# A change to a kernel

A Trainium2 kernel in Tile. Each change is traced through the code before it is run; then its result is given, and at the end why.

## The kernel

This version passes the check below. Parts that the changes do not touch are left out, as marked.

~~~python
import math
from contextlib import ExitStack
import numpy as np
import concourse.bass as bass
import concourse.tile as tile
from concourse import mybir
from concourse.masks import make_identity
F32 = mybir.dt.float32
F16 = mybir.dt.float16
BF16 = mybir.dt.bfloat16
I32 = mybir.dt.int32
U8 = mybir.dt.uint8
FP8 = mybir.dt.float8e4
AF = mybir.ActivationFunctionType
ALU = mybir.AluOpType
AX = mybir.AxisListType
P = 128
B = 2
T = 128
D = 256
S = 2048
NCH = 16
NEG = -1e30
RND = 1.5 * 2.0**23
SIZE = {F32: 4, I32: 4, mybir.dt.uint32: 4, F16: 2, BF16: 2, U8: 1}
SLOTS = ((64, 48), (512, 8), (1024, 14), (2048, 10), (4096, 13))
NE, NP = 4, 8
PACE = {}
def bc(ap, axis, n):
    ap = ap.unsqueeze(axis)
    shape = list(ap.shape)
    shape[axis] = n
    return ap.to_broadcast(shape)
class Net:
    def __init__(self, tc, ctx, I):
        self.tc, self.nc, self.I = tc, tc.nc, I
        nc = self.nc
        self.c = ctx.enter_context(tc.tile_pool(name="cst", bufs=1))
        self.s = ctx.enter_context(tc.tile_pool(name="wrk", bufs=1))
        self.pp = ctx.enter_context(tc.tile_pool(name="psm", bufs=1, space=bass.MemoryType.PSUM))
        self.dr = ctx.enter_context(tc.tile_pool(name="drm", bufs=1, space=bass.MemoryType.DRAM))
        self.n = 0
        self.cx, self.kv, self.streams, self.done, self.busy = {}, {}, {}, set(), False
        self.idf = self.const("idf", [P, P], F32)
        make_identity(nc, self.idf)
# ... lines 46 to 51 left out
        nc.gpsimd.memset(self.ones, 1.0)
        self.b14 = self.const("b14", [P, 1], F32)
        nc.gpsimd.memset(self.b14, 10.0 * math.log(2.0))
        self.oneb = self.const("oneb", [P, P], BF16)
        nc.gpsimd.memset(self.oneb, 1.0)
        self.iota = self.const("iota", [P, 32], F32)
        nc.gpsimd.iota(self.iota, [[1, 32]], base=0, channel_multiplier=0, allow_small_or_imprecise_dtypes=True)
# ... lines 59 to 74 left out
    def name(self, s):
        self.n += 1
        return f"{s}_{self.n}"
    def const(self, tag, shape, dt):
        return self.c.tile(shape, dt, tag=tag, name=tag)
    def t(self, tag, shape, dt=F32, bufs=1):
        n = SIZE[dt]
        for k in shape[1:]:
            n *= k
        size, num = next((s, k) for s, k in SLOTS if n <= s)
        return self.s.tile([P] + list(shape[1:]), dt, tag=f"s{size}", name=self.name(tag), bufs=num)[: shape[0]]
    def x_tile(self, b):
        return self.c.tile([P, D], F32, tag=f"x{b}", name=self.name("x"), bufs=2)
    def ps(self, shape=(P, 512), dt=F32):
        tag, k = (("xs", 3), ("bg", 2))[self.th[2]]
        return self.pp.tile(list(shape), dt, tag=tag, name=self.name(tag), bufs=k)
    def acc(self, shape):
        tag = ("xav", "bav")[self.th[2]]
        return self.pp.tile(list(shape), F32, tag=tag, name=self.name(tag), bufs=1)
    def mm(self, out, lhsT, rhs, start, stop):
        self.nc.tensor.matmul(out, lhsT, rhs, start=start, stop=stop)
    def mm3(self, out, lh, ll, rh, rl, start, stop):
        self.mm(out, lh, rh, start, False)
        self.mm(out, lh, rl, False, False)
        self.mm(out, ll, rh, False, stop)
    def tr(self, out, in_):
        n = in_.shape[0]
        self.nc.tensor.transpose(out, in_, self.ident[in_.dtype][:n, :n])
    def split(self, src, hi, lo, scale=None, hi_eng="act", lo_eng="dve"):
        nc = self.nc
        if hi_eng == "act":
            if scale is None:
                nc.scalar.copy(hi, src)
            else:
                nc.scalar.mul(hi, src, scale)
        elif scale is None:
            nc.vector.tensor_copy(hi, src)
        else:
            nc.vector.tensor_scalar(hi, src, scale, None, ALU.mult)
        if scale is not None:
            nc.vector.scalar_tensor_tensor(lo, src, scale, hi, ALU.mult, ALU.subtract)
        elif lo_eng == "pool":
            nc.gpsimd.tensor_tensor(lo, src, hi, ALU.subtract)
        else:
            nc.vector.tensor_tensor(lo, src, hi, ALU.subtract)
    def load(self, tag, name, shape, dt=F32, bufs=1, src=None):
        t = self.t(tag, shape, dt, bufs)
        self.nc.sync.dma_start(t, self.I[name] if src is None else src)
        return t
    def rstd(self, out, var, eps, scale=1.0, tag="rs"):
        nc = self.nc
        n, p = var.shape[-1], var.shape[0]
        h = self.t(f"{tag}h{n}", [P, n], bufs=2)[:p]
        t = self.t(f"{tag}t{n}", [P, n], bufs=2)[:p]
        r = self.t(f"{tag}r{n}", [P, n], bufs=2)[:p]
        nc.vector.tensor_scalar(h, var, 0.5 * scale, 0.5 * eps, ALU.mult, ALU.add)
        ti, ri = t.bitcast(I32), r.bitcast(I32)
        nc.vector.tensor_scalar(ti, h.bitcast(I32), 1, None, ALU.arith_shift_right)
        nc.vector.tensor_scalar(ri, ti, -1.0, float(0x5F3759DF - (1 << 22) - (1 << 31)), ALU.mult, ALU.add)
        for k in range(3):
            if n == 1:
                nc.vector.scalar_tensor_tensor(t, r, h, r, ALU.mult, ALU.mult)
            else:
                nc.vector.tensor_tensor(t, r, r, ALU.mult)
                nc.vector.tensor_tensor(t, t, h, ALU.mult)
            nc.vector.scalar_tensor_tensor(out if k == 2 else r, t, 1.5, r, ALU.subtract, ALU.mult)
    def ln(self, out, x, b, eps=1e-5):
        nc = self.nc
        st = self.t("lnst", [P, 6])
        mv = self.t("lnmv", [P, 2])
        r = self.t("lnr", [P, 1])
        nc.vector.bn_stats(st, x)
        nc.vector.bn_aggr(mv, st)
        self.rstd(r, mv[:, 1:2], eps)
        nc.vector.tensor_scalar(out, x, mv[:, 0:1], r, ALU.subtract, ALU.mult)
    def xnorm(self, x, b):
        xn = self.t("xn", [P, D], bufs=2)
        self.ln(xn, x, b)
        return xn
    def transT(self, src, b, n=2):
        ps = self.ps([P, n, T])
        for k in range(n):
            self.tr(ps[:, k], src[:, k * P : (k + 1) * P])
        return ps
    def xT32(self, xn, b):
        ps = self.transT(xn, b)
        o = self.t("xT", [P, 2, T], bufs=2)
        self.nc.scalar.copy(o, ps)
        return o
    def xT16(self, xn, b):
        ps = self.transT(xn, b)
        h = self.t("xTh", [P, 2, T], F16, bufs=2)
        l = self.t("xTl", [P, 2, T], F16, bufs=2)
        self.split(ps, h, l)
        return h, l
    def prep_ctx(self, b):
        nc = self.nc
        idx = self.t("idx", [P, NCH])
        nc.gpsimd.iota(idx, [[1, NCH]], base=0, channel_multiplier=NCH, allow_small_or_imprecise_dtypes=True)
        I = self.I
        m8 = self.load("m8", "", [P, NCH], U8, src=I["maskN"][b])
        cn = [self.load("cn", "", [P, 8, P], src=I["ctxN"][b][:, 8 * k : 8 * k + 8]) for k in range(2)]
        hs = [slice(1024 * k, 1024 * k + 1024) for k in range(2)]
        mr = [self.load("mr", "", [P, 1024], U8, src=I["maskR"][b : b + 1, h].to_broadcast([P, 1024])) for h in hs]
        cT = [self.load("cT", "", [P, 1024], src=I["ctxT"][b][:, h]) for h in hs]
        mf = self.t("mf", [P, NCH])
        nc.vector.tensor_copy(mf, m8)
        key = self.t("key", [P, NCH])
        nc.vector.memset(key, 1e6)
        nc.vector.copy_predicated(key, m8, idx)
        mn = self.t("mn", [P, 1])
        nc.vector.tensor_reduce(mn, key, AX.X, ALU.min)
        ps = self.ps()
        self.tr(ps[:1, :P], mn)
        m1 = self.t("m1", [1, 1])
        nc.vector.tensor_reduce(m1, ps[:1, :P], AX.X, ALU.min)
        self.mm(ps[:, 256:257], self.ones[:1, :], m1, True, True)
        oh = self.t("oh", [P, NCH])
        nc.vector.tensor_scalar(oh, idx, ps[:, 256:257], None, ALU.is_equal)
        pr = self.ps()
        for j in range(NCH):
            self.mm(pr[:, 0:1], cn[j // 8][:, j % 8], oh[:, j : j + 1], j == 0, j == NCH - 1)
        row = self.t("row", [P, 1])
        nc.vector.tensor_copy(row, pr[:, 0:1])
        h = self.const(f"cTh{b}", [P, S], F16)
        l = self.const(f"cTl{b}", [P, S], F16)
        ah = self.const(f"cah{b}", [P, NCH, P + 1], F16)
        al = self.const(f"cal{b}", [P, NCH, P], F16)
        for k in range(2):
            cs = self.t("cs", [P, 1024])
            nc.vector.tensor_copy(cs, row.to_broadcast([P, 1024]))
            nc.vector.copy_predicated(cs, mr[k], cT[k])
            self.split(cs, h[:, hs[k]], l[:, hs[k]], lo_eng="pool")
        yield 8
        for k in range(2):
            js = slice(8 * k, 8 * k + 8)
            nc.vector.tensor_tensor(cn[k], cn[k], bc(mf[:, js], 2, P), ALU.mult)
            self.split(cn[k], ah[:, js, :P], al[:, js], lo_eng="pool")
        nc.vector.tensor_copy(ah[:, :, P], mf)
        self.cx[b] = h, l, ah, al
        self.done.add(f"ctx{b}")
        yield 4
    def wait(self, key):
        while key not in self.done:
            yield 1
    def xattn(self, b, x, L):
        nc = self.nc
        cTh, cTl, cah, cal = self.cx[b]
        I = self.I
        xT = self.xT32(self.xnorm(x, b), b)
        sc = 1.0 / math.sqrt(128.0)
        st = [dict() for _ in range(8)]
        xg = lambda sh: self.pp.tile(sh, F32, tag="xg", name=self.name("xg"), bufs=1)
        xt = lambda tag, sh, dt=F32, k=1: self.s.tile(sh, dt, tag=tag, name=self.name(tag), bufs=k)
        ya = xt("xya", [P, D], F32, 2)
        def wload(g):
            s = st[g]
            s["wq"] = xt("xwq", [P, 2, D], F32, 2)
            nc.sync.dma_start(s["wq"], I[f"{L}_Wq"][:, :, g * D : (g + 1) * D])
            s["wk"] = xt("xwk", [P, P], F32, 2)
            nc.sync.dma_start(s["wk"], I[f"{L}_WkT"][:, g])
        def wload2(g):
            s = st[g]
            s["wv"] = xt("xwv", [P, P], F32, 2)
            nc.sync.dma_start(s["wv"], I[f"{L}_Wv"][:, g])
            s["wo"] = xt("xwo", [P, 2, D], F32, 2)
            nc.sync.dma_start(s["wo"], I[f"{L}_Wo"][:, 2 * g : 2 * g + 2])
        def qproj(g):
            s = st[g]
            wq = s.pop("wq")
            pq = xg([P, 2, T])
            for i in range(2):
                for c in range(2):
                    self.mm(pq[:, i], wq[:, c, i * P : (i + 1) * P], xT[:, c], c == 0, c == 1)
            q = xt("xq", [P, 2 * T], F32, 2)
            nc.scalar.copy(q, pq.rearrange("p a t -> p (a t)"))
            s["q32"] = q
        def qk(g):
            s = st[g]
            pq = xg([P, 2 * T])
            self.mm(pq, s.pop("wk"), s.pop("q32"), True, True)
            qh = xt("xqh", [P, 2 * T], F16, 3)
            ql = xt("xql", [P, 2 * T], F16, 3)
            self.split(pq, qh, ql)
            s["q"] = qh, ql
        def maxes(g, k):
            s = st[g]
            if k == 0:
                s["mx"] = xt("xmx", [P, 2, 4], F32, 2)
            for i in range(2):
                pt = self.ps()
                self.mm(pt, s["q"][0][:, i * T : (i + 1) * T], cTh[:, 512 * k : 512 * k + 512], True, True)
                nc.vector.tensor_reduce(s["mx"][:, i, k : k + 1], pt, AX.X, ALU.max)
        def mrow(g):
            m = xt("xm", [P, 2], F32, 2)
            nc.vector.tensor_reduce(m, st[g].pop("mx"), AX.X, ALU.max, negate=True)
            hl = xt("xmh", [P, 2, 2], BF16, 2)
            nc.vector.tensor_copy(hl[:, :, 0], m)
            nc.vector.tensor_tensor(hl[:, :, 1], m, hl[:, :, 0], ALU.subtract)
            pm = self.pp.tile([P, 2, T], BF16, tag="xg", name=self.name("xg"), bufs=1)
            for i in range(2):
                self.tr(pm[:2, i], hl[:, i])
            row = xt("xrow", [P, 2, T], BF16, 2)
            nc.vector.tensor_copy(row[:2], pm[:2])
            st[g]["row"] = row[:2].rearrange("p a t -> p (a t)")
            st[g]["P"] = []
        def expo(g, pc):
            qh, ql = st[g]["q"]
            ex = xt("xE", [P, 4, 2 * T], F32, NE)
            for a in range(2):
                pt = self.ps([P, 2, 2 * T])
                for k in range(2):
                    j = 4 * pc + 2 * a + k
                    self.mm(pt[:, k], self.oneb[:2], st[g]["row"], True, False)
                    self.mm3(pt[:, k], cTh[:, j * P : (j + 1) * P], cTl[:, j * P : (j + 1) * P], qh, ql, False, True)
                nc.scalar.activation(ex[:, 2 * a : 2 * a + 2], pt, AF.Exp, bias=self.b14, scale=sc)
            hl = xt("xP", [P, 2, 4, 2 * T], F16, NP)
            ph, pl = hl[:, 0], hl[:, 1]
            self.split(ex, ph, pl, hi_eng="act" if pc % 2 else "dve", lo_eng="pool")
            st[g]["P"].append((ph, pl))
        def av(g, k):
            Pp = st[g]["P"]
            if k == 0:
                st[g]["pa"] = self.pp.tile([P, 2, P + 1], F32, tag="xav", name=self.name("xav"), bufs=1)
            pa = st[g]["pa"]
            i = k // 2
            for j in range(8 * (k % 2), 8 * (k % 2) + 8):
                ph, pl = (z[:, j % 4, i * T : (i + 1) * T] for z in Pp[j // 4])
                self.mm(pa[:, i], ph, cah[:, j], j == 0, False)
                self.mm(pa[:, i, :P], ph, cal[:, j], False, False)
                self.mm(pa[:, i], pl, cah[:, j], False, j == NCH - 1)
            if k < 3:
                return
            rs = xt("xrs", [P, 2, 1], F32, 2)
            nc.vector.tensor_scalar(rs, pa[:, :, P : P + 1], 1e-30, None, ALU.max)
            nc.vector.reciprocal(rs, rs)
            o = xt("xo", [P, 2, P], F32, 1)
            for i in range(2):
                nc.vector.tensor_scalar(o[:, i], pa[:, i, :P], rs[:, i], None, ALU.mult)
            st[g] = {"o": o, "wv": st[g].get("wv"), "wo": st[g].get("wo")}
        def otr(g):
            o = st[g].pop("o")
            po = xg([P, 2, T])
            for i in range(2):
                self.tr(po[:, i], o[:, i])
            oc = xt("xoc", [P, 2 * T], F32, 1)
            nc.scalar.copy(oc, po.rearrange("p a t -> p (a t)"))
            st[g]["oc"] = oc
        def vproj(g):
            pv = xg([P, 2, T])
            self.mm(pv.rearrange("p a t -> p (a t)"), st[g].pop("wv"), st[g].pop("oc"), True, True)
            OT = xt("xOT", [P, 2, T], F32, 1)
            nc.scalar.copy(OT, pv)
            st[g]["OT"] = OT
        def oproj(g):
            OT, wo = st[g].pop("OT"), st[g].pop("wo")
            py = xg([P, D])
            for i in range(2):
                self.mm(py, OT[:, i], wo[:, i], i == 0, i == 1)
            out = self.x_tile(b) if g == 7 else ya
            nc.vector.tensor_tensor(out, py, ya if g else x, ALU.add)
            return out
        ok = lambda g: 0 <= g < 8
        for g in range(2):
            wload(g)
            qproj(g)
            qk(g)
        for k in range(4):
            maxes(0, k)
        yield 8
        for tau in range(40):
            g, k = divmod(tau, 4)
            if k == 0:
                if ok(g + 2):
                    wload(g + 2)
                if ok(g - 1):
                    wload2(g - 1)
                if ok(g):
                    mrow(g)
            if ok(g):
                expo(g, k)
            if k == 0 and ok(g + 2):
                qproj(g + 2)
            if k == 2 and ok(g + 2):
                qk(g + 2)
            if ok(g + 1):
                maxes(g + 1, k)
            e = tau - 5
            if ok(e // 4):
                av(e // 4, e % 4)
            if ok(g - 2):
                if k == 1:
                    otr(g - 2)
                elif k == 2:
                    vproj(g - 2)
                elif k == 3:
                    xo = oproj(g - 2)
            if tau == 28:
                self.busy = False
                self.done.add("first")
            yield 3.9
        yield 2
        return xo
    def softplus(self, out, z, tag):
        nc = self.nc
        sh = list(z.shape)
        e, s, s2, p = (self.t(f"{tag}{k}", sh) for k in range(4))
        nc.vector.scalar_tensor_tensor(e, z, -1.0, z, ALU.mult, ALU.max)
        nc.scalar.activation(e, e, AF.Exp, scale=-1.0)
        nc.vector.tensor_scalar(s, e, 2.0, None, ALU.add)
        nc.vector.reciprocal(s, s)
        nc.vector.tensor_tensor(s, s, e, ALU.mult)
        nc.vector.tensor_tensor(s2, s, s, ALU.mult)
        nc.vector.tensor_scalar(p, s2, 1.0 / 13, None, ALU.mult)
        for k in (11, 9, 7, 5, 3):
            nc.vector.scalar_tensor_tensor(p, p, 1.0 / k, s2, ALU.add, ALU.mult)
        nc.vector.scalar_tensor_tensor(p, p, 1.0, s, ALU.add, ALU.mult)
        nc.vector.tensor_scalar(e, z, 0.0, None, ALU.max)
        nc.vector.scalar_tensor_tensor(out, p, 2.0, e, ALU.mult, ALU.add)
    def mamba(self, b, x):
        nc = self.nc
        t = lambda tag, sh, dt=F32: self.t(f"ma_{tag}", sh, dt)
        I = self.I
        vec = self.load("ma_vec", "L0a_vec", [P, 2, 19])
# ... lines 399 to 404 left out
        A = t("A", [P, 2, 16])
        nc.vector.tensor_scalar(A, vec[:, :, 3:], 88.7, None, ALU.min)
        nc.scalar.activation(A, A, AF.Exp)
        dm = t("dm", [P, 2, 16])
        nc.vector.reciprocal(dm, A)
        nc.vector.tensor_scalar(dm, dm, 200.0, None, ALU.mult)
        nc.vector.tensor_scalar(A, A, -1.0, None, ALU.mult)
        sel = t("sel", [64, 32], F16)
        nc.vector.tensor_tensor(sel, self.idf[:64, :32], self.idf[:64, 32:64], ALU.add)
        xn = self.xnorm(x, b)
        xT = self.xT32(xn, b)
        yield 5
        ps = self.ps([P, 4, T])
        for n in range(4):
            for c in range(2):
                self.mm(ps[:, n], Win[:, c, n * P : (n + 1) * P], xT[:, c], c == 0, c == 1)
        xcp = t("xcp", [P, 2, T + 3])
        nc.vector.memset(xcp[:, :, 0:3], 0.0)
        nc.scalar.copy(xcp[:, :, 3:], ps[:, 0:2])
        sr = t("sr", [P, 2, T])
        th = t("th", [P, 2, T])
        nc.scalar.activation(th, ps[:, 2:4], AF.Tanh, scale=0.5)
        nc.vector.scalar_tensor_tensor(sr, th, 1.0, ps[:, 2:4], ALU.add, ALU.mult)
        yield 4
        pc = self.ps([P, 2, T])
        for o in range(2):
            for c in range(2):
                for k in range(4):
                    self.mm(pc[:, o], conv[c][:, k, o * P : (o + 1) * P], xcp[:, c, k : k + T],
                            c == 0 and k == 0, c == 1 and k == 3)
        xs = t("xs", [P, 2, T])
        nc.vector.tensor_tensor(xs, pc, bc(cb, 2, T), ALU.add)
        th2 = t("th2", [P, 2, T])
        u = t("u", [P, 2, T])
        nc.scalar.activation(th2, xs, AF.Tanh, scale=0.5)
        nc.vector.tensor_scalar(u, xs, 0.5, None, ALU.mult)
        nc.vector.scalar_tensor_tensor(u, th2, 1.0, u, ALU.add, ALU.mult)
# ... lines 442 to 447 left out
        dl = t("dl", [P, T])
        nc.scalar.copy(dl, pd[:, 0])
        bch = t("bch", [64, T], F16)
        nc.vector.tensor_copy(bch, pd[:64, 1])
        nc.vector.tensor_tensor(bch[32:64], pd[32:64, 1], bch[32:64], ALU.subtract)
        pe = self.ps([P, 2, T])
        for o in range(2):
# ... lines 455 to 463 left out
        def bcast(n0):
            pb = self.ps([P, 4, T])
            for k in range(4):
                self.mm(pb[:, k], sel[:, n0 + k : n0 + k + 1].to_broadcast([64, P]), bch, True, True)
            return pb
        f = lambda a: a.rearrange("p n t -> p (n t)")
        for o in range(2):
            for half in range(2):
# ... lines 472 to 492 left out
        po = self.ps([P, D])
# ... lines 494 to 497 left out
        xo = self.x_tile(b)
# ... lines 499 to 530 left out
        nc.vector.tensor_reduce(am, src, AX.X, ALU.max, apply_absolute_value=True)
        nc.vector.tensor_scalar(am, am, 1e-5, None, ALU.max)
        sc = self.t(f"{tag}sc", [P, 1])
# ... lines 534 to 541 left out
    def bitffn(self, b, x):
# ... lines 543 to 545 left out
        pt = self.ps([P, 2, T], BF16)
# ... lines 547 to 549 left out
        nc.scalar.copy(qT, pt)
        yield from self.wait("bit")
        w = self.bw
        nc.vector.tensor_tensor(am, am, w["mw1"], ALU.mult)
# ... lines 554 to 566 left out
        pt = self.ps([P, 8, T], BF16)
# ... lines 568 to 572 left out
        py = self.ps([P, D])
# ... lines 574 to 576 left out
        xo = self.x_tile(b)
# ... lines 578 to 580 left out
    def gelu2(self, out, h, h2):
        nc = self.nc
        nc.vector.tensor_scalar(h2, h2, 0.044715, 1.0, ALU.mult, ALU.add)
        nc.vector.tensor_tensor(h2, h2, h, ALU.mult)
        nc.scalar.activation(h2, h2, AF.Tanh, scale=0.7978845608028654)
        nc.vector.scalar_tensor_tensor(out, h2, 1.0, h, ALU.add, ALU.mult)
    def center(self, w, n):
        nc = self.nc
        p = w.shape[0]
        g = w.rearrange("p (h d) -> p h d", d=16)
        m = self.t("ctr", [P, n], bufs=2)[:p]
        nc.vector.tensor_reduce(m, g, AX.X, ALU.add)
        nc.vector.tensor_scalar(m, m, 1.0 / 16, None, ALU.mult)
        nc.vector.tensor_tensor(g, g, bc(m, 2, 16), ALU.subtract)
    def ln16(self, k, g, bt, tag):
        nc = self.nc
        p = k.shape[0]
        k3 = k.rearrange("p (h d) -> p h d", d=16)
        sq = self.t(f"{tag}sq", [P, D])[:p]
        nc.scalar.activation(sq, k, AF.Square)
        v = self.t(f"{tag}v", [P, 16])[:p]
        nc.vector.tensor_reduce(v, sq.rearrange("p (h d) -> p h d", d=16), AX.X, ALU.add)
        self.rstd(v, v, 1e-6, 1.0 / 16)
        nc.vector.tensor_tensor(k3, k3, bc(v, 2, 16), ALU.mult)
        nc.vector.tensor_tensor(k3, k3, bc(g[:p], 1, 16), ALU.mult)
        nc.vector.tensor_tensor(k3, k3, bc(bt[:p], 1, 16), ALU.add)
    def prep_x1(self):
        nc = self.nc
        I = self.I
# ... lines 610 to 616 left out
        self.split(wt, wh, wl, scale=256.0, hi_eng="dve")
        self.xw = self.dr.tile([P, 3, D], F32, tag="x1w", name="x1w")
        for b in range(B):
            KS = self.dr.tile([8, P, S], F16, tag=f"x1k{b}", name=f"x1k{b}")
            VS = self.dr.tile([8, P, NCH, 34], F32, tag=f"x1v{b}", name=f"x1v{b}")
            DS = self.dr.tile([P, 2, 2, 8, 16], F32, tag=f"x1d{b}", name=f"x1d{b}")
            KR = KS.rearrange("r (i k e) s -> k (r i) e s", i=2, k=4)
            nc.sync.dma_start(KR[3], I["ones16"].to_broadcast([16, 16, S]))
            V = [self.t("x1_V", [P, 4, 4, 34]) for _ in range(2)]
            for v in V:
                nc.vector.memset(v.rearrange("p r j (i e) -> p (r j i) e", e=17)[:, :, 16:17], 1.0)
            for a in range(4):
# ... lines 629 to 632 left out
                K = self.t("x1_K", [P, 4, D])
# ... lines 634 to 686 left out
            KD = self.t("x1_KD", [P, 2, 2, 8, 16])
# ... lines 688 to 698 left out
    def prep_sa(self):
        nc = self.nc
        self.sw = self.dr.tile([2, P, 3, D], F32, tag="saw", name="saw")
        for i, k in enumerate("qk"):
            w = self.t("sa_w", [P, 3, D])
            nc.sync.dma_start(w[:, :2], self.I[f"L2a_{k}"])
            nc.sync.dma_start(w[:, 2], self.I["L2a_vec"][:, D * i : D * i + D].to_broadcast([P, D]))
            self.center(w.rearrange("p c d -> p (c d)"), 48)
            nc.sync.dma_start(self.sw[i], w)
            yield 4
        self.done.add("sa")
    def x1(self, b, x):
        nc = self.nc
        I = self.I
        M = P - 1
# ... lines 714 to 721 left out
        xT = self.xT32(xn, b)
        yield 6
        yield from self.wait(f"x1{b}")
        KSd, VSd, DSd = self.kv[b]
        Wq = self.load("x1_Wq", "", [P, 3, D], src=self.xw)
        KD = self.load("x1_KD", "", [P, 2, 2, 8, 16], src=DSd)
        KD, VD = KD[:, 0], KD[:, 1]
        pq = self.ps([P, D])
# ... lines 730 to 737 left out
        nc.vector.tensor_tensor(qa, q3, bc(w["kb"], 1, 16), ALU.mult)
        nc.vector.tensor_reduce(qb, qa, AX.X, ALU.add)
        nc.vector.tensor_tensor(qa, q3, bc(w["kw"], 1, 16), ALU.mult)
        QS = t("QS", [P, 16, 64], F16)
# ... lines 742 to 747 left out
        QB = t("QB", [P, 8, 2, T], F16)
# ... lines 749 to 751 left out
        def stackq(r0, n):
            pt = self.ps([P, n, T], F16)
            for r in range(n):
                self.tr(pt[:, r], QS[:, 2 * (r0 + r) : 2 * (r0 + r) + 2].rearrange("p a e -> p (a e)"))
            nc.vector.tensor_copy(QB[0:64, r0 : r0 + n, 0], pt[0:64])
            nc.scalar.copy(QB[64:128, r0 : r0 + n, 1], pt[64:128])
        stackq(0, 8)
        pt = self.transT(q, b)
# ... lines 760 to 768 left out
        nc.scalar.activation(ed, ed, AF.Exp, scale=0.25)
# ... lines 770 to 772 left out
        pt = self.transT(ed.rearrange("p h k -> p (h k)"), b)
        eT = t("eT", [P, 2, T])
        nc.scalar.copy(eT, pt)
        po = self.ps([P, D])
# ... lines 777 to 781 left out
        mx = t("mx", [P, 16, 4])
        m = t("m", [P, 16])
        ks = {}
        V = {}
        def maxima(r, a):
            if a == 0:
                ks[r] = t("KS", [P, NCH, P], F16)
                nc.sync.dma_start(ks[r].rearrange("p j s -> p (j s)"), KSd[r])
            i, a = divmod(a, 4)
            pt = self.ps([P, 4, P])
            self.mm(pt[:, :, :M], QB[:, r, i], ks[r][:, 4 * a : 4 * a + 4, :M], True, True)
            nc.vector.tensor_reduce(mx[:, 2 * r + i, a : a + 1], pt[:, :, :M], AX.XY, ALU.max)
        def setmax(r):
            h = slice(2 * r, 2 * r + 2)
            nc.vector.tensor_reduce(m[:, h], mx[:, h], AX.X, ALU.max, negate=True)
            nc.vector.tensor_copy(QS[:, h, 50], m[:, h])
            nc.vector.tensor_tensor(QS[:, h, 51], m[:, h], QS[:, h, 50], ALU.subtract)
            stackq(r, 1)
        OT = []
# ... lines 801 to 844 left out
        py = self.ps([P, D])
        for c in range(2):
            self.mm(py, oT[:, c], Wo[:, c], c == 0, c == 1)
        xo = self.x_tile(b)
# ... lines 849 to 852 left out
    def causal(self, b, x):
# ... lines 854 to 856 left out
        wo = self.load("ca_o", "L1a_o", [P, 2, D])
# ... lines 858 to 864 left out
        xT = self.xT32(xa, b)
        yield 6
        pq = self.ps([P, 4, T])
# ... lines 868 to 870 left out
        qk = t("qk", [P, 4, T])
        nc.scalar.copy(qk, pq)
        pv = self.ps([P, D])
# ... lines 874 to 877 left out
        pc = self.ps([P, T])
# ... lines 879 to 887 left out
        nc.scalar.activation(e, e, AF.Exp, bias=m, scale=1.0 / 16, accum_out=s)
        nc.vector.reciprocal(s, s)
        pt = self.transT(e, b, 1)
# ... lines 891 to 893 left out
        po = self.ps([P, D])
# ... lines 895 to 899 left out
        py = self.ps([P, D])
        for c in range(2):
            self.mm(py, oT[:, c], wo[:, c], c == 0, c == 1)
        xo = self.x_tile(b)
        nc.vector.tensor_tensor(xo, py, xn, ALU.add)
        yield 6
        return xo
    def dequant(self, W, c, a, sc, q):
        nc = self.nc
        n = 512 // q
# ... lines 910 to 922 left out
    def prep_fp4(self):
        nc = self.nc
        I = self.I
        self.fw = {k: self.dr.tile([4, P, 2, 2, 512], F16, tag=f"fw_{k}", name=f"fw_{k}") for k in "gud"}
        for blk in range(4):
            for k in "gud":
# ... lines 929 to 939 left out
                W = self.t("fp_W", [P, 2, 2, 512], F16)
# ... lines 941 to 944 left out
    def fp4ffn(self, b, x):
        nc = self.nc
        xn = self.xnorm(x, b)
        pt = self.ps([P, 2, T])
# ... lines 949 to 953 left out
        self.split(pt, xh, xl)
        yield from self.wait("fp4")
        py = self.acc([P, D])
        for n in range(0, 16, 4):
            W = {k: self.load("fp_W", "", [P, 2, 2, 512], F16, src=self.fw[k][n // 4]) for k in "gud"}
# ... lines 959 to 981 left out
        xo = self.x_tile(b)
# ... lines 983 to 985 left out
    def selfattn(self, b, x):
# ... lines 987 to 993 left out
        for i, k in enumerate(("qg", "qb", "kg", "kb")):
            w[k + "n"] = vec[:, 512 + 16 * i : 528 + 16 * i]
        yield from self.wait("sa")
        for i, k in enumerate("qk"):
            w[k] = self.load(f"sa_{k}", "", [P, 3, D], src=self.sw[i])
            w["b" + k] = w[k][:, 2]
        xn = self.xnorm(x, b)
        xT = self.xT32(xn, b)
# ... lines 1002 to 1012 left out
        pt = self.transT(r["q"], b)
# ... lines 1014 to 1016 left out
        KB = [t("KB", [P, 8, T]) for _ in range(2)]
        for hf in range(2):
            nc.vector.tensor_tensor(KB[hf], bc(pk[:, hf], 1, 8), bc(self.bmask, 2, T), ALU.mult)
        E = []
# ... lines 1021 to 1036 left out
        po = self.acc([P, D])
# ... lines 1038 to 1050 left out
        py = self.ps([P, D])
        for c in range(2):
            self.mm(py, oT[:, c], w["o"][:, c], c == 0, c == 1)
        xo = self.x_tile(b)
# ... lines 1055 to 1060 left out
        th = self.t(f"{tag}th", [P, n, P], bufs=2)
# ... lines 1062 to 1069 left out
        pt = self.transT(a.rearrange("p n i -> p (n i)"), b, n)
# ... lines 1071 to 1089 left out
        pl = self.ps([P, 32])
# ... lines 1091 to 1095 left out
        nc.vector.tensor_reduce(m, pl, AX.X, ALU.max, negate=True)
        nc.scalar.activation(p, pl, AF.Exp, bias=m, accum_out=s)
# ... lines 1098 to 1111 left out
        py = self.acc([P, D])
        ps = self.ps([P, 2, 2, P])
# ... lines 1114 to 1131 left out
        xo = self.x_tile(b)
# ... lines 1133 to 1135 left out
    def topidx(self, val, b):
        nc = self.nc
        m8 = self.t("m8", [P, 8])
        i8 = self.t("i8", [P, 8], mybir.dt.uint32)
        ix = self.t("ix", [P, 8])
        nc.vector.max(m8, val)
        nc.vector.max_index(i8, m8, val)
        nc.vector.tensor_copy(ix, i8)
        return ix
    def ssd(self, b, x):
# ... lines 1146 to 1166 left out
        def proj(i):
            p = self.ps([P, cols[i][1]])
            for c in range(2):
                self.mm(p, uT[:, c], win[i][:, c], c == 0, c == 1)
            return p
# ... lines 1172 to 1185 left out
        R = t("R", [P, 8, T])
# ... lines 1187 to 1193 left out
        nc.scalar.activation(zz, pz, AF.Tanh, scale=0.5)
# ... lines 1195 to 1198 left out
        G = t("G", [P, T])
        nc.vector.tensor_tensor(G, pg, self.up, ALU.mult)
        yield 6
        E = t("E", [P, 8, T])
# ... lines 1203 to 1208 left out
        py = self.ps()
# ... lines 1210 to 1214 left out
        nc.vector.tensor_tensor(xs3, xs3, bc(w["D"], 2, 64), ALU.mult)
        nc.vector.tensor_tensor(xs, xs, py, ALU.add)
        nc.vector.scalar_tensor_tensor(xs, xs, 0.5, zz, ALU.mult, ALU.mult)
        pt = self.transT(xs, b, 4)
        yT = t("yT", [P, 4, T])
        nc.scalar.copy(yT, pt)
        po = self.ps([P, D])
# ... lines 1222 to 1224 left out
        xo = self.x_tile(b)
# ... lines 1226 to 1228 left out
    def qdq(self, out, v, n, eng2):
# ... lines 1230 to 1232 left out
        A = self.t("qd_A", [P, n * 32])
        v3 = v.rearrange("p (n k) -> p n k", k=32)
        nc.vector.tensor_reduce(am, v3, AX.X, ALU.max, apply_absolute_value=True)
# ... lines 1236 to 1246 left out
    def prep_mx(self):
        nc = self.nc
        self.mw = {}
        for k, n in (("w13", 8), ("w2", 4)):
            W = self.mw[k] = self.dr.tile([n, P, 2, 512], BF16, tag=f"mw_{k}", name=f"mw_{k}")
            for i in range(n):
# ... lines 1253 to 1257 left out
                for c in range(2):
                    for a in range(4):
                        self.tr(pt[:, c, a], q[:, a, c])
                wt = self.t("mx_wt", [P, 2, 512], BF16)
                nc.scalar.copy(wt, pt.rearrange("p c a n -> p c (a n)"))
                nc.sync.dma_start(W[i], wt)
                yield 2
        self.done.add("mx")
    def mx(self, b, x):
        nc = self.nc
        t = lambda tag, sh, dt=F32: self.t(f"mx_{tag}", sh, dt)
        gate = self.load("mx_gate", "L3f_gate", [P, 2, 8])
        s13 = self.load("mx_s13", "L3f_s13", [P, 2, 512])
# ... lines 1271 to 1273 left out
        xn = self.xnorm(x, b)
        xT = self.xT32(xn, b)
        yield 5
        pl = self.ps([P, 8])
        for c in range(2):
            self.mm(pl, xT[:, c], gate[:, c], c == 0, c == 1)
        sc, ch, tmp = t("sc", [P, 8]), t("ch", [P, 8]), t("tmp", [P, 8])
        nc.scalar.activation(sc, pl, AF.Tanh, scale=0.5)
        nc.vector.tensor_scalar(sc, sc, 0.5, 0.5, ALU.mult, ALU.add)
        nc.vector.tensor_tensor(ch, sc, eb, ALU.add)
        ix = self.topidx(ch, b)
        wk, s = t("wk", [P, 2]), t("s", [P, 1])
        oh = t("oh", [P, 2, 8])
        DG = t("DG", [P, 2, 8, T], BF16)
        for k in range(2):
            nc.vector.tensor_scalar(oh[:, k], self.iota[:, :8], ix[:, k : k + 1], None, ALU.is_equal)
            nc.vector.scalar_tensor_tensor(tmp, oh[:, k], 1.0, sc, ALU.mult, ALU.mult, accum_out=wk[:, k : k + 1])
            for e in range(8):
                nc.vector.tensor_scalar(DG[:, k, e], self.idb, oh[:, k, e : e + 1], None, ALU.mult)
        nc.vector.tensor_scalar(s, wk[:, 0:1], wk[:, 1:2], 1e-20, ALU.add, ALU.add)
        nc.vector.reciprocal(s, s)
        r = t("r", [P, 2, D])
        for k in range(2):
            nc.vector.tensor_scalar(wk[:, k : k + 1], wk[:, k : k + 1], s, None, ALU.mult)
            nc.vector.tensor_scalar(r[:, k], xn, wk[:, k : k + 1], None, ALU.mult)
        yield 8
        yield from self.wait("mx")
        def route(r):
            q = t("q", [P, 2, D], BF16)
            self.qdq(q.rearrange("p k d -> p (k d)"), r.rearrange("p k d -> p (k d)"), 16, nc.vector)
            M = []
            for k in range(2):
                m = t("M", [P, 2, 8, T], BF16)
                for c in range(2):
                    for a in range(2):
                        pt = self.ps([P, 4, T])
                        self.mm(pt, q[:, k, c * P : (c + 1) * P], DG[:, k, 4 * a : 4 * a + 4], True, True)
                        nc.scalar.copy(m[:, c, 4 * a : 4 * a + 4], pt)
                M.append(m)
            return M
        M = route(r)
# ... lines 1315 to 1317 left out
        for k in range(2):
            ph = self.ps()
            for e in range(8):
                for c in range(2):
                    self.mm(ph, M[k][:, c, e], w[e][:, c], e + c == 0, e + c == 8)
            th = t("th", [P, D])
            nc.scalar.activation(th, ph[:, :D], AF.Tanh, scale=0.5)
            nc.vector.scalar_tensor_tensor(th, th, 1.0, ph[:, :D], ALU.add, ALU.mult)
            nc.vector.scalar_tensor_tensor(h[:, k], th, 0.5, ph[:, D:], ALU.mult, ALU.mult)
            yield 5
        M = route(h)
        yield 8
        py = self.acc([P, D])
        ps = self.ps([P, 2, 2, P])
        for c in range(2):
            self.mm(ps.rearrange("p a g n -> p (a g n)"), xT[:, c], s13[:, c], c == 0, c == 1)
        aT = self.swiglu(ps.rearrange("p a g n -> p a (g n)"), 2, None, b, "mx_s")
        for c in range(2):
            self.mm(py, aT[:, c], s2[:, c], c == 0, False)
        yield 4
        for a in range(4):
            w = self.load("mx_w2", "", [P, 2, 2, D], BF16, src=self.mw["w2"][a].rearrange("p c (e n) -> p c e n", e=2))
            for k in range(2):
                for e in range(2):
                    for c in range(2):
                        self.mm(py, M[k][:, c, 2 * a + e], w[:, c, e], False, a == 3 and k + e + c == 3)
        xo = self.x_tile(b)
        nc.vector.tensor_tensor(xo, py, x, ALU.add)
        yield 6
        return xo
    def chain(self, b):
        me = self.th
        self.streams[b] = me
        me[4] = b
        me[2] = None
        x = self.x_tile(b)
        self.nc.sync.dma_start(x, self.I["x"][b])
        if b:
            yield from self.wait("first")
        yield from self.wait(f"ctx{b}")
        for f in (self.xattn0, self.mamba, self.bitffn, self.x1, self.causal, self.fp4ffn, self.xattn2, self.selfattn,
                  self.moe, self.xattn3, self.ssd, self.mx):
            if f in (self.xattn0, self.xattn2, self.xattn3):
                me[2] = None
                while self.busy or self.other()[2] == 0 and not self.other()[3]:
                    yield 1
                self.busy = True
                me[2], me[3] = 0, True
            else:
                self.swap()
            me[6] = PACE.get((f.__name__, b), 1.0)
            x = yield from f(b, x)
            me[2], me[3] = None, False
        self.nc.sync.dma_start(self.O[b], x)
    def other(self):
        return self.streams.get(1 - self.th[4], [0, 0, None, False])
    def swap(self):
        if self.th[4] is not None:
            self.th[2] = 1 if self.other()[2] != 1 else 0
    def drive(self, gens):
        th = [[0.0, g, 1, False, None, k, 1.0] for k, g in enumerate(gens)]
        res = {}
        while th:
            self.th = a = min(th, key=lambda z: z[0])
            try:
                a[0] += next(a[1]) * a[6]
            except StopIteration as e:
                res[a[5]] = e.value
                th.remove(a)
        return res
    def xattn0(self, b, x):
        return self.xattn(b, x, "L0")
    def xattn2(self, b, x):
        return self.xattn(b, x, "L2")
    def xattn3(self, b, x):
        return self.xattn(b, x, "L3")
    def back(self):
        for f in (lambda: self.prep_ctx(1), self.prep_bit, self.prep_x1, self.prep_sa, self.prep_fp4, self.prep_mx):
            self.th[6] = PACE.get((getattr(f, "__name__", "ctx"), 2), 1.0)
            yield from f()
    def run(self, out):
        self.O = out
        self.drive([self.prep_ctx(0)])
        self.drive([self.chain(0), self.chain(1), self.back()])
def layout(inputs):
    A = {k: np.asarray(v) for k, v in inputs.items()}
    o = {}
    ct = A["ctx_1024"]
    c4 = ct.reshape(B, P, NCH, 128)
    o["ctxT"] = c4.transpose(0, 3, 2, 1).reshape(B, P, S)
    o["ctxN"] = c4
    o["ctxD"] = c4[:, P - 1].transpose(0, 2, 1)
    mk = A["mask_BxS2_bf1"].reshape(B, P, NCH)
    mk = mk.view(np.uint8) if mk.dtype == np.bool_ else mk
    o["maskN"] = mk
    o["maskR"] = mk.transpose(0, 2, 1).reshape(B, S)
# ... lines 1414 to 1419 left out
    def rows(w, q):
        return w.reshape(q, P, -1).transpose(1, 0, 2)
# ... lines 1422 to 1454 left out
    def pairs(g, u):
        return rows(np.stack([g.reshape(D, 2, P), u.reshape(D, 2, P)], 2).reshape(D, 512), 2)
# ... lines 1457 to 1472 left out
def kernel(**inputs):
    import concourse.bacc as bacc
    from concourse.bass_utils import run_bass_kernel_spmd
    arrays = layout(inputs)
    nc = bacc.Bacc("TRN2", target_bir_lowering=False, num_devices=1)
    I = {k: nc.dram_tensor(f"in_{k}", v.shape, mybir.dt.from_np(v.dtype), kind="ExternalInput").ap() for k, v in arrays.items()}
    out = nc.dram_tensor("out", (B, T, D), F32, kind="ExternalOutput").ap()
    with tile.TileContext(nc, schedule_with_timeline_sim=True) as tc:
        with ExitStack() as ctx:
            Net(tc, ctx, I).run(out)
    r = run_bass_kernel_spmd(nc, [{f"in_{k}": v for k, v in arrays.items()}], core_ids=[0])
    return r.results[0]["out"]
~~~

## The check

Each version is built for the chip and then run in the instruction-level simulator with its race detector on. The run must end, and the outputs must be finite and agree with the reference within bounds. A version can fail by a data race, a semaphore race, a deadlock, NaN or inf, wrong values, a read of memory that it has not written, or a refusal by the build. The simulator fills memory that was never written with NaN and refuses most reads of bytes that still belong to an earlier tile. Tile gives a tile its slot at its first write; tiles of one tag take their slots in the order in which the code first writes them, while other ready work may be reordered; a deadlock over slots is found when the kernel is built. The race detector takes semaphore waits and drains, with what follows from them, as order. Queue order serves between TensorE's matmuls and transposes, except in the row-tile case below; on another engine it does not order a compute instruction's write after an earlier compute instruction's read, whatever the distance. It also counts as data races, when nothing orders them, two engines on one PSUM bank and 32-partition quadrant, reads included; two matmuls from different row tiles of one tiling mode into one bank and quadrant; and two Pool instructions in which different Q7 cores both read or both write the same 16 partitions, the cores being counted from each operand's start partition. A wait on an engine's compute instruction covers its earlier compute instructions. Most reads of SBUF or PSUM bytes last written under another tensor's name are refused, padding included.

## Change 1, to the kernel above

~~~diff
--- before.py
+++ after.py
@@ -23,8 +23,13 @@
 NEG = -1e30
 RND = 1.5 * 2.0**23
 SIZE = {F32: 4, I32: 4, mybir.dt.uint32: 4, F16: 2, BF16: 2, U8: 1}
-SLOTS = ((64, 48), (512, 8), (1024, 14), (2048, 10), (4096, 13))
-NE, NP = 4, 8
+SLOTS = ((64, 64), (512, 10), (1024, 14), (2048, 10), (4096, 13))
+NE, NP, NT = 2, 3, 7
+LAG, FREE = 4, 15
+HI = (1, 1)
+OS = 1
+EXC = 0
+MXW = "xattn2"
 PACE = {}
 def bc(ap, axis, n):
     ap = ap.unsqueeze(axis)
@@ -89,8 +94,8 @@
         tag, k = (("xs", 3), ("bg", 2))[self.th[2]]
         return self.pp.tile(list(shape), dt, tag=tag, name=self.name(tag), bufs=k)
     def acc(self, shape):
-        tag = ("xav", "bav")[self.th[2]]
-        return self.pp.tile(list(shape), F32, tag=tag, name=self.name(tag), bufs=1)
+        tag, k = (("xv", 2), ("bav", 1))[self.th[2]]
+        return self.pp.tile(list(shape), F32, tag=tag, name=self.name(tag), bufs=k)
     def mm(self, out, lhsT, rhs, start, stop):
         self.nc.tensor.matmul(out, lhsT, rhs, start=start, stop=stop)
     def mm3(self, out, lh, ll, rh, rl, start, stop):
@@ -224,7 +229,7 @@
         xT = self.xT32(self.xnorm(x, b), b)
         sc = 1.0 / math.sqrt(128.0)
         st = [dict() for _ in range(8)]
-        xg = lambda sh: self.pp.tile(sh, F32, tag="xg", name=self.name("xg"), bufs=1)
+        hd = [dict() for _ in range(16)]
         xt = lambda tag, sh, dt=F32, k=1: self.s.tile(sh, dt, tag=tag, name=self.name(tag), bufs=k)
         ya = xt("xya", [P, D], F32, 2)
         def wload(g):
@@ -242,137 +247,127 @@
         def qproj(g):
             s = st[g]
             wq = s.pop("wq")
-            pq = xg([P, 2, T])
+            xg = self.pp.tile([P, 2 * T], F32, tag="xv", name=self.name("xv"), bufs=2)
             for i in range(2):
                 for c in range(2):
-                    self.mm(pq[:, i], wq[:, c, i * P : (i + 1) * P], xT[:, c], c == 0, c == 1)
-            q = xt("xq", [P, 2 * T], F32, 2)
-            nc.scalar.copy(q, pq.rearrange("p a t -> p (a t)"))
-            s["q32"] = q
+                    self.mm(xg[:, i * T : (i + 1) * T], wq[:, c, i * P : (i + 1) * P], xT[:, c], c == 0, c == 1)
+            s["q32"] = xt("xq", [P, 2 * T], F32, 2)
+            nc.scalar.copy(s["q32"], xg)
         def qk(g):
             s = st[g]
-            pq = xg([P, 2 * T])
-            self.mm(pq, s.pop("wk"), s.pop("q32"), True, True)
-            qh = xt("xqh", [P, 2 * T], F16, 3)
-            ql = xt("xql", [P, 2 * T], F16, 3)
-            self.split(pq, qh, ql)
+            xg = self.pp.tile([P, 2 * T], F32, tag="xv", name=self.name("xv"), bufs=2)
+            self.mm(xg, s.pop("wk"), s.pop("q32"), True, True)
+            qh = xt("xqh", [P, 2 * T], F16, 2)
+            ql = xt("xql", [P, 2 * T], F16, 2)
+            self.split(xg, qh, ql)
             s["q"] = qh, ql
-        def maxes(g, k):
-            s = st[g]
+        def scores(h, k):
+            qh, ql = (z[:, (h % 2) * T : (h % 2 + 1) * T] for z in st[h // 2]["q"])
             if k == 0:
-                s["mx"] = xt("xmx", [P, 2, 4], F32, 2)
+                hd[h]["m"] = xt("xm", [P, 2], F32, 6)
+            m = hd[h]["m"][:, k : k + 1]
+            mx = xt("xmx", [P, 2], F32, 2)
+            pts = []
+            for a in range(2):
+                pt = self.ps()
+                r = slice(1024 * k + 512 * a, 1024 * k + 512 * a + 512)
+                self.mm3(pt, qh, ql, cTh[:, r], cTl[:, r], True, True)
+                nc.vector.tensor_reduce(mx[:, a : a + 1], pt, AX.X, ALU.max)
+                pts.append(pt)
+            nc.vector.tensor_reduce(m, mx, AX.X, ALU.max)
+            bi = xt("xbi", [P, 1], F32, 2)
+            nc.vector.tensor_scalar(bi, m, -sc, 10.0 * math.log(2.0), ALU.mult, ALU.add)
+            ex = xt("xE", [P, 1024], F32, NE)
+            for a in range(2):
+                nc.scalar.activation(ex[:, 512 * a : 512 * a + 512], pts[a], AF.Exp, bias=bi, scale=sc)
+            hl = xt("xP", [P, 2, 1024], F16, NP)
+            self.split(ex, hl[:, 0], hl[:, 1], hi_eng="act" if HI[k] else "dve", lo_eng="pool")
+            pT = hd[h][k] = xt("xPT", [P, 16, T], F16, NT)
+            nc.sync.dma_start(pT, hl.rearrange("p a s -> p (a s)"), transpose=True)
+        def av(h, k):
+            pT = hd[h].pop(k)
+            if k == 0:
+                hd[h]["pa"] = self.pp.tile([P, 2, P + 1], F32, tag="xv", name=self.name("xv"), bufs=2)
+            pa = hd[h]["pa"][:, k]
+            for j in range(8):
+                c = 8 * k + j
+                self.mm(pa, pT[:, j], cah[:, c], j == 0, False)
+                self.mm(pa[:, :P], pT[:, j], cal[:, c], False, False)
+                self.mm(pa, pT[:, 8 + j], cah[:, c], False, j == 7)
+            if k == 0:
+                return
+            m, pa = hd[h]["m"], hd[h]["pa"]
+            M, w = xt("xM", [P, 1], F32, 2), xt("xw", [P, 2], F32, 2)
+            rs, t = xt("xrs", [P, 2], F32, 2), xt("xr", [P, 1], F32, 2)
+            nc.vector.tensor_reduce(M, m, AX.X, ALU.max)
+            nc.vector.tensor_scalar(w, m, M, None, ALU.subtract)
+            nc.scalar.activation(w, w, AF.Exp, scale=sc)
             for i in range(2):
-                pt = self.ps()
-                self.mm(pt, s["q"][0][:, i * T : (i + 1) * T], cTh[:, 512 * k : 512 * k + 512], True, True)
-                nc.vector.tensor_reduce(s["mx"][:, i, k : k + 1], pt, AX.X, ALU.max)
-        def mrow(g):
-            m = xt("xm", [P, 2], F32, 2)
-            nc.vector.tensor_reduce(m, st[g].pop("mx"), AX.X, ALU.max, negate=True)
-            hl = xt("xmh", [P, 2, 2], BF16, 2)
-            nc.vector.tensor_copy(hl[:, :, 0], m)
-            nc.vector.tensor_tensor(hl[:, :, 1], m, hl[:, :, 0], ALU.subtract)
-            pm = self.pp.tile([P, 2, T], BF16, tag="xg", name=self.name("xg"), bufs=1)
-            for i in range(2):
-                self.tr(pm[:2, i], hl[:, i])
-            row = xt("xrow", [P, 2, T], BF16, 2)
-            nc.vector.tensor_copy(row[:2], pm[:2])
-            st[g]["row"] = row[:2].rearrange("p a t -> p (a t)")
-            st[g]["P"] = []
-        def expo(g, pc):
-            qh, ql = st[g]["q"]
-            ex = xt("xE", [P, 4, 2 * T], F32, NE)
-            for a in range(2):
-                pt = self.ps([P, 2, 2 * T])
-                for k in range(2):
-                    j = 4 * pc + 2 * a + k
-                    self.mm(pt[:, k], self.oneb[:2], st[g]["row"], True, False)
-                    self.mm3(pt[:, k], cTh[:, j * P : (j + 1) * P], cTl[:, j * P : (j + 1) * P], qh, ql, False, True)
-                nc.scalar.activation(ex[:, 2 * a : 2 * a + 2], pt, AF.Exp, bias=self.b14, scale=sc)
-            hl = xt("xP", [P, 2, 4, 2 * T], F16, NP)
-            ph, pl = hl[:, 0], hl[:, 1]
-            self.split(ex, ph, pl, hi_eng="act" if pc % 2 else "dve", lo_eng="pool")
-            st[g]["P"].append((ph, pl))
-        def av(g, k):
-            Pp = st[g]["P"]
-            if k == 0:
-                st[g]["pa"] = self.pp.tile([P, 2, P + 1], F32, tag="xav", name=self.name("xav"), bufs=1)
-            pa = st[g]["pa"]
-            i = k // 2
-            for j in range(8 * (k % 2), 8 * (k % 2) + 8):
-                ph, pl = (z[:, j % 4, i * T : (i + 1) * T] for z in Pp[j // 4])
-                self.mm(pa[:, i], ph, cah[:, j], j == 0, False)
-                self.mm(pa[:, i, :P], ph, cal[:, j], False, False)
-                self.mm(pa[:, i], pl, cah[:, j], False, j == NCH - 1)
-            if k < 3:
-                return
-            rs = xt("xrs", [P, 2, 1], F32, 2)
-            nc.vector.tensor_scalar(rs, pa[:, :, P : P + 1], 1e-30, None, ALU.max)
-            nc.vector.reciprocal(rs, rs)
-            o = xt("xo", [P, 2, P], F32, 1)
-            for i in range(2):
-                nc.vector.tensor_scalar(o[:, i], pa[:, i, :P], rs[:, i], None, ALU.mult)
-            st[g] = {"o": o, "wv": st[g].get("wv"), "wo": st[g].get("wo")}
+                nc.vector.tensor_scalar(rs[:, i : i + 1], pa[:, i, P:], w[:, i : i + 1], None, ALU.mult)
+            nc.vector.tensor_scalar(t, rs[:, :1], rs[:, 1:], 1e-30, ALU.add, ALU.max)
+            nc.vector.reciprocal(t, t)
+            nc.vector.tensor_scalar(w, w, t, None, ALU.mult)
+            if h % 2 == 0:
+                st[h // 2]["o"] = xt("xo", [P, 2, P], F32, 2)
+            o = st[h // 2]["o"][:, h % 2]
+            if OS:
+                nc.scalar.mul(o, pa[:, 0, :P], w[:, :1])
+            else:
+                nc.vector.tensor_scalar(o, pa[:, 0, :P], w[:, :1], None, ALU.mult)
+            nc.vector.scalar_tensor_tensor(o, pa[:, 1, :P], w[:, 1:], o, ALU.mult, ALU.add)
         def otr(g):
             o = st[g].pop("o")
-            po = xg([P, 2, T])
+            xg = self.pp.tile([P, 2 * T], F32, tag="xv", name=self.name("xv"), bufs=2)
             for i in range(2):
-                self.tr(po[:, i], o[:, i])
-            oc = xt("xoc", [P, 2 * T], F32, 1)
-            nc.scalar.copy(oc, po.rearrange("p a t -> p (a t)"))
-            st[g]["oc"] = oc
+                self.tr(xg[:, i * T : (i + 1) * T], o[:, i])
+            st[g]["oc"] = xt("xoc", [P, 2 * T], F32, 1)
+            nc.scalar.copy(st[g]["oc"], xg)
         def vproj(g):
-            pv = xg([P, 2, T])
-            self.mm(pv.rearrange("p a t -> p (a t)"), st[g].pop("wv"), st[g].pop("oc"), True, True)
-            OT = xt("xOT", [P, 2, T], F32, 1)
-            nc.scalar.copy(OT, pv)
-            st[g]["OT"] = OT
+            xg = self.pp.tile([P, 2 * T], F32, tag="xv", name=self.name("xv"), bufs=2)
+            self.mm(xg, st[g].pop("wv"), st[g].pop("oc"), True, True)
+            st[g]["OT"] = xt("xOT", [P, 2 * T], F32, 1)
+            nc.scalar.copy(st[g]["OT"], xg)
         def oproj(g):
             OT, wo = st[g].pop("OT"), st[g].pop("wo")
-            py = xg([P, D])
+            xg = self.pp.tile([P, D], F32, tag="xv", name=self.name("xv"), bufs=2)
             for i in range(2):
-                self.mm(py, OT[:, i], wo[:, i], i == 0, i == 1)
+                self.mm(xg, OT[:, i * T : (i + 1) * T], wo[:, i], i == 0, i == 1)
             out = self.x_tile(b) if g == 7 else ya
-            nc.vector.tensor_tensor(out, py, ya if g else x, ALU.add)
+            nc.vector.tensor_tensor(out, xg, ya if g else x, ALU.add)
             return out
-        ok = lambda g: 0 <= g < 8
+        ok = lambda h: 0 <= h < 16
         for g in range(2):
             wload(g)
-            qproj(g)
-            qk(g)
-        for k in range(4):
-            maxes(0, k)
-        yield 8
-        for tau in range(40):
-            g, k = divmod(tau, 4)
-            if k == 0:
-                if ok(g + 2):
-                    wload(g + 2)
-                if ok(g - 1):
-                    wload2(g - 1)
-                if ok(g):
-                    mrow(g)
-            if ok(g):
-                expo(g, k)
-            if k == 0 and ok(g + 2):
-                qproj(g + 2)
-            if k == 2 and ok(g + 2):
-                qk(g + 2)
-            if ok(g + 1):
-                maxes(g + 1, k)
-            e = tau - 5
-            if ok(e // 4):
-                av(e // 4, e % 4)
-            if ok(g - 2):
-                if k == 1:
-                    otr(g - 2)
-                elif k == 2:
-                    vproj(g - 2)
-                elif k == 3:
-                    xo = oproj(g - 2)
-            if tau == 28:
+        qproj(0)
+        qk(0)
+        yield 5
+        for h in range(16 + LAG + 4):
+            e = h - LAG
+            if h % 2 == 0 and ok(h):
+                if ok(h + 4):
+                    wload(h // 2 + 2)
+                wload2(h // 2)
+            if ok(h):
+                scores(h, 0)
+            if ok(h + 2 - h % 2):
+                (qk if h % 2 else qproj)(h // 2 + 1)
+            if ok(e):
+                av(e, 0)
+            yield 3.3
+            if e % 2 == 0 and ok(e - 2):
+                otr(e // 2 - 1)
+            if e % 2 and ok(e - 3):
+                vproj((e - 3) // 2)
+            if e % 2 == 0 and ok(e - 4):
+                xo = oproj(e // 2 - 2)
+            if ok(h):
+                scores(h, 1)
+            if ok(e):
+                av(e, 1)
+            if h == FREE:
                 self.busy = False
                 self.done.add("first")
-            yield 3.9
+            yield 3.3
         yield 2
         return xo
     def softplus(self, out, z, tag):
@@ -1359,13 +1354,14 @@
                   self.moe, self.xattn3, self.ssd, self.mx):
             if f in (self.xattn0, self.xattn2, self.xattn3):
                 me[2] = None
-                while self.busy or self.other()[2] == 0 and not self.other()[3]:
+                while self.busy or EXC and self.other()[2] == 0 and not self.other()[3]:
                     yield 1
                 self.busy = True
                 me[2], me[3] = 0, True
             else:
                 self.swap()
             me[6] = PACE.get((f.__name__, b), 1.0)
+            self.done.add(f.__name__)
             x = yield from f(b, x)
             me[2], me[3] = None, False
         self.nc.sync.dma_start(self.O[b], x)
@@ -1394,6 +1390,8 @@
     def back(self):
         for f in (lambda: self.prep_ctx(1), self.prep_bit, self.prep_x1, self.prep_sa, self.prep_fp4, self.prep_mx):
             self.th[6] = PACE.get((getattr(f, "__name__", "ctx"), 2), 1.0)
+            if f == self.prep_mx and MXW:
+                yield from self.wait(MXW)
             yield from f()
     def run(self, out):
         self.O = out
~~~

### Trace

1. The diff, hunk by hunk.
- Constants: `SLOTS` s64 48→64, s512 8→10; `NE, NP, NT = 2, 3, 7`; `LAG, FREE = 4, 15`; `EXC = 0`.
- `acc`: side 0 uses PSUM tag `xv`, 2 bufs, instead of `xav`.
- `xattn` head: `xg` lambda removed, `hd` added.
- `xattn` body: all projections and `pa` use `xv` (2 bufs); new `scores` (PSUM `xs`, SBUF `xm, xmx, xbi, xE, xP, xPT`, one DMA transpose); `av` merges two halves; new 24-trip loop.
- `chain`: the wait for a side-0 non-attention neighbour is switched off; `done.add(f.__name__)`.
- `back`: `prep_mx` is delayed until `xattn2`.

2. PSUM banks. Before: xs 3, bg 2, xav 1, bav 1, xg 1 = 8. After: xs 3, bg 2, xv 2, bav 1 = 8. `pa` is 2×129×4 = 1032 B, `xg` 1024 B; each fits a 2 KiB bank.

3. SBUF per partition, changed tags only. s64: +1 KiB; s512: +1 KiB. `xE`: 4×4 KiB → 2×4 KiB, −8. `xP`: 8×4 → 3×4, −20. `xPT`: 16×128×2 = 4 KiB ×7, +28. `xqh`, `xql`: −1 together. `xo`: +1. `xrow`: −1. Net about +1 KiB. The total cannot be formed, since constants are left out.

4. The DMA transpose, `nc.sync.dma_start(pT, hl.rearrange("p a s -> p (a s)"), transpose=True)`. The Trainium skill, page "DMA: Bandwidth & Descriptors", requires HWDGE, an SBUF destination, a 2-byte dtype and a partition count that is a multiple of 16. SP, `pT` in SBUF, F16 and 128 meet all four, and all transposes come from SP, one stream. The source is [128, 2048], the destination [128, 16, 128]. `av` needs `pT[s, j, t] = hl[t, 128j + s]`: j 0..7 high part, 8..15 low part. The Trainium skill does not say how a 3-D destination is mapped or whether it is accepted, so this remains open.

5. Values. Columns of `cTh` are ordered (chunk, p) by `ctxT`; `cah[:, c]` is chunk c with p on partitions. Half k covers columns 1024k..1024k+1023, chunks 8k..8k+7, which matches `c = 8 * k + j`. `bi = -sc*m + 10 ln 2` caps `ex` at 1024, finite in F16. The merge weights `exp(sc*(m - M))` scale numerators and the mask-sum column alike. Both groups share a bank: `pa[:, 1]` starts after `pa[:, 0]` has had its last matmul; a start flag clears bits, not data (the Trainium skill, page "PSUM — Partial Sum Buffer"), so half 0 stays readable.

6. Loop bounds. `wload`: 0, 1, then h=0 gives `wload(2)`, h=10 gives `wload(7)`; `ok(h + 4)` stops at h=12. `qproj(h//2+1)` at even h, `qk` at odd h: h=12 `qproj(7)`, h=13 `qk(7)`. `otr(0)` h=6, `vproj(0)` h=7, `oproj(0)` h=8; `otr(7)` h=20, `vproj(7)` h=21, `oproj(7)` h=22. Every dictionary key is set before it is popped.

7. SBUF slots, one stream. `xPT` (7): by the end of h=3 eight tiles are written and none read. The 8th (`scores(3,1)`) needs (0,0) released by `av(0,0)`, traced at h=4 after `scores(4,0)`, the 9th, which needs `av(0,1)`. The transposes stall on SP; their sources hold 2 of 3 `xP` slots; `scores(4,1)` takes the third. `av(0,·)` needs only earlier transposes, `xv` and DVE/ACT. Tile reorders ready work, so this drains. Steady state repeats it.
`xwv`/`xwo` (2): `wload2(2)` at h=4 needs `vproj(0)` (h=7) and `oproj(0)` (h=8), whose attention data comes from heads 0 and 1 and nothing from `wload2(2)`; likely no cycle. `xwq`: `wload(2)` needs `qproj(0)`, done; `xwk` needs `qk(0)`, done. `xqh` (2): `qk(2)` at h=3 needs `scores(1,·)`, earlier. `xm` (6): m(h) lives until `av(h,1)` at h+4, five live.

8. `xv`, one stream. Order in a trip: `qproj`/`qk`, `pa(e)`, `otr`/`vproj`, `oproj`, then `av(e,1)` releases `pa`. One slot holds `pa`, the other rotates. Can the rotating tile stick? `oproj(g)` is released by an add into `ya`, already live, or `x_tile`. `qk` at h=5 needs `xqh` slot of q(1), freed by `scores(3,1)` matmuls, which need `xs`, `xE`, `xP`. `xP` count: (3,1) written while the 7 earlier transposes have slots, so it proceeds. Closed for a lone stream.

9. Two streams. `busy` clears at `h == FREE` = 15, the end of the last `scores`; `first` lets chain 1 start `xattn0` on side 0 while chain 0 runs h=16..23, 6.6 time units each. Chain 1 (call it Y): prologue, `yield 5`, then trips; its h=j lies about 5 units behind X's h=16+j, so Y's first half of trip j falls between X's second half of 16+j and 17+j, or overlaps it.
- `xv`: Y's `pa` starts at Y h=4, time offset 5+26.4 = 31.4; X's last `pa` (e=15, h=19) ends in trace at offset 3×6.6+3.3 = 23.1. No two `pa` are open together.
- `xya` (2): X's and Y's, enough.
- `xm` (6): X holds m(12..15) at h=16, falling by one a trip as Y adds one; at most five or six.
- `xPT`: X holds 8 in trace terms at h=16 (heads 12..15), released two a trip as Y adds two; X's transposes are all first in tag order, and X's `av` need only `xv`.
- Does Y block `xv` against X's `pa`? Y's `qproj(0)`, `qk(0)`: `xq` free; `xqh` holds X's q(6), q(7); q(6) frees after `scores(13,1)`. Y's `qk(1)` needs q(7), freed by the `scores(15,1)` matmuls; those need `xE`/`xP` progress: transposes up to (12,1), which need X's `pa(9)`, earlier in `xv` order. Free.
- `xwv`/`xwo`: X holds wv(6), wv(7), wo(6), wo(7) until h=19..22. Y's `wload2(0)` waits; its first use is Y h=7. A pending DMA blocks nothing else in the scheduler, apart from the later first writes of its tag and what depends on it. Y's `qk(2)` (h=3) needs Y's `scores(1,1)` matmuls, needing `xP` room: transposes up to Y(0,0) or so, i.e. X's `pa(12)`, `pa(13)`, traced at offsets 0 and 6.6, before 24.8. No cycle found.

10. `EXC = 0`. An `xattn` may start while the neighbour runs a side-0 layer. `acc` on side 0 (in `fp4ffn`, `selfattn` and `moe`, for example) then holds one `xv` slot over several yields. If that `py` is still open when `pa` is open and `otr`/`qproj` is requested, three tiles compete for two slots; `qproj(h=4)` precedes `pa(0)` and `av(0,1)` follows with no `xv` request between until h=6, where `otr(0)` sits inside `pa(2)`. `pa(2)` release needs only `av(2,1)`, and `otr(0)` can follow it, so reordering still resolves it; `pa(3)` follows `otr` in order without cycle. Shared `xs`: `scores` holds two of three banks, neither released before both have been reduced into `m`. The neighbour's live ranges are in left-out lines (fp4ffn, moe, selfattn).

11. Engines. `nc.scalar.mul(o, pa[:, 0, :P], w[:, :1])` reads PSUM with a pointer scale, which the Trainium skill, page "ScalarE: Activation LUTs", allows. ACT and DVE on one bank are serialised by Tile. Each DVE op has one PSUM tensor input. Pool touches `ex`, `hl` in SBUF only. `prep_mx` waits on `xattn2`, set before `mx` polls.

12. Weighing. No certain fault follows from the printed lines. Open risks, in order: the builder's handling of the 3-D transpose destination (refusal or wrong layout), a slot deadlock from `xPT` at 7 with lookahead 9 or from `EXC = 0`, SBUF growth of 1 KiB. The riskiest new access is the read of `pT` in `av`, closed by `c = 8 * k + j` and `pT[:, 8 + j]` matching the flattened `(a s)` order. A pass is forecast, with deadlock next.

Verdict before the run: it passes the check (chance of passing: 57 in 100).

### Result

The version passed the check.

## Why change 1 passed

A near version was refused by the build:

~~~text
ValueError: Not enough space for pool "wrk" with 173.5625 kb per partition, max_allocated=0 in MemoryType.SB. There was 168.03125 kb per partition left
  Pool allocated at kernel.py:40
  line 1471, in kernel: with ExitStack() as ctx:
~~~

From that version to this one (the hunks that bear on the fault; 7 others are left out):

~~~diff
--- before.py
+++ after.py
@@ -24,7 +24,11 @@
 RND = 1.5 * 2.0**23
 SIZE = {F32: 4, I32: 4, mybir.dt.uint32: 4, F16: 2, BF16: 2, U8: 1}
-SLOTS = ((64, 48), (512, 8), (1024, 14), (2048, 10), (4096, 10))
-NE, NP, NT = 4, 4, 10
-LAG, FREE, HP = 5, 14, 100
+SLOTS = ((64, 64), (512, 10), (1024, 14), (2048, 10), (4096, 13))
+NE, NP, NT = 2, 3, 7
+LAG, FREE = 4, 15
+HI = (1, 1)
+OS = 1
+EXC = 0
+MXW = "xattn2"
 PACE = {}
 def bc(ap, axis, n):
~~~

The tightest place is SBUF space in pool `wrk`. The rule comes from the message: the pool's slots must fit in what is left, 168.03125 kb per partition. The near version asked for 173.5625, which is 5.53125 too many.

`xE` (1024 F32), `xP` (2×1024 F16) and the new `xPT` (16×128 F16) each take 4 KiB a slot. The near `NE, NP, NT = 4, 4, 10` gave 18 slots, 72 KiB. Here `NE, NP, NT = 2, 3, 7` gives 12 slots, 48 KiB: −24. `SLOTS` spends part of that: s4096 10→13 is +12, s64 48→64 is +1, s512 8→10 is +1, counting each slot at its class size. The net is −10, so about 163.56 kb, roughly 4.5 below the limit. In the passing kernel the three-way total was also 48 KiB (`xE` 16, `xP` 32), so `xPT` is paid for entirely by cutting `NE` and `NP`.

The price is slot pressure: with `LAG` 4, nine `xPT` tiles are requested before `av(0, 0)`, against seven slots. `av(0, ·)` reads only the first two transposes, so slots free, and the build found no deadlock. How the 3-D transpose behaves on a chip: not run.

The trace in hindsight. Steps 3 and 7 decided it; step 3's +1 KiB recounts correctly, but step 12 ranked space last, where the margin is about 4.5 KiB.

Step 9 is false in "about 5 units behind": `self.busy = False` precedes `yield 3.3`, so the lag is about 1.7 to 2.7. Y's first half of trip j therefore falls before X's second half of trip 16+j, not after it. X's last `pa` ends 26.4 after the release, not 23.1, still before 31.4. On the same clock `pa(12)` and `pa(13)` open at 3.3 and 9.9, not 0 and 6.6, still before 24.8.

Step 9's "A pending DMA blocks nothing else" was a guess about the builder; step 10 rested on left-out lines. Step 8 is false for g = 0 in calling `ya` already live: `oproj(0)` is its first write, and it takes one of the two `xya` slots there. The result settles, for the build and simulator, the transpose layout (step 4), the slot deadlock doubts and space.

To carry over. When a change adds a multi-slot SBUF tag such as a transpose destination, multiply bytes per slot by bufs for every altered tag and compare the net with the passing version. Then check that the reduced slot counts still let the earliest reader run.
